# A change to a kernel

A Trainium2 kernel in raw Bass. Each change is traced through the code before it is run; then its result is given, and at the end why.

## The inputs

From the reference program:

~~~python
kernel_name = 'mk_conv_attn_hybrid_d2_conv_nhwc256_r2_672dbb'
~~~

The reference program's inputs, by name, type and shape:

~~~text
x: float32 [4, 32, 32, 128]
L0_conv_v_w: float32 [128, 256]
L0_conv_v_b: float32 [256]
L0_conv_qd_w: float32 [128, 144]
L0_conv_qd_b: float32 [144]
L0_conv_qs_w: float32 [128, 72]
L0_conv_qw_w: float32 [128, 72]
L0_conv_qw_b: float32 [72]
L0_conv_out_w: float32 [256, 128]
L0_conv_out_b: float32 [128]
L0_conv_prior: float32 [1, 1, 1, 1, 9, 2]
L0_conv_dscale: float32 [1, 1, 1, 8, 1, 1]
L1_attn_W_x: float32 [256, 128]
L1_attn_b_x: float32 [256]
L1_attn_W_slice: float32 [32, 32]
L1_attn_b_slice: float32 [32]
L1_attn_W_temp: float32 [1, 32]
L1_attn_b_temp: float32 [1]
L1_attn_W_out: float32 [128, 256]
L1_attn_b_out: float32 [128]
L1_ffn_Wr: float32 [128, 8]
L1_ffn_br: float32 [8]
L1_ffn_ln_g: float32 [8, 128]
L1_ffn_ln_b: float32 [8, 128]
L1_ffn_W1: float32 [8, 128, 512]
L1_ffn_b1: float32 [8, 512]
L1_ffn_W2: float32 [8, 512, 128]
L1_ffn_b2: float32 [8, 128]
~~~

## The kernel

This version passes the check below. Parts that the changes do not touch are left out, as marked.

~~~python
from contextlib import ExitStack
from collections import namedtuple
import concourse.bass as bass
from concourse import mybir
F32 = mybir.dt.float32
I32 = mybir.dt.int32
U32 = mybir.dt.uint32
ALU = mybir.AluOpType
ACT = mybir.ActivationFunctionType
AX = mybir.AxisListType.X
P = 128
B, HH, WW, C = 4, 32, 32, 128
# ... lines 13 to 15 left out
G, GC, K = 8, 32, 9
NI, NU, NV = 2, 2, 3
# ... lines 18 to 32 left out
IMAGES_GROUPS = B * G
# ... lines 34 to 36 left out
TURN_STEPS = G // 2
MAX_SCALE = 6.0
GN_GROUP = 4
HG, S, DH = 4, 32, 32
LOG_NEG_LOG_EPS = 2.625792
EPS = 1e-5
E, HID = 8, 512
HJ = HID // P
EJ = E * HJ
TOP = 2
ROWS = TOP * NT + E - 1
TURNS = (ROWS + 3) // 4
CHUNKS = (0, 8, 16, ROWS)
RING = 4
GROUP_SLOTS = PARTS * len(CHUNK_SETS)
SLOTS = G * GROUP_SLOTS
LAST = IMAGES_GROUPS * GROUP_SLOTS
ALL_CHUNKS = LAST // PARTS
PREP_SLOTS = 22
COLUMN_SLOTS = tuple(range(13, 13 + COLUMN_STEPS))
COLUMN, TURN, SCALE = 4, 30, 40
TURN_PREP = tuple((31 + h, TURN + h) for h in range(TURN_STEPS))
PE_PREP = ((0, 0), (5, 2), (8, 3)) + tuple((COLUMN_SLOTS[c], COLUMN + c) for c in range(COLUMN_STEPS)) + TURN_PREP
ACT_PREP = (((0, 0), (8, 3)) + tuple((COLUMN_SLOTS[c], COLUMN + c) for c in range(1, NT))
            + ((23, SCALE), (27, 27)) + TURN_PREP)
DVE_PREP = (((1, 1), (5, 2), (9, 3), (10, 20), (11, 15))
            + tuple((COLUMN_SLOTS[c], COLUMN + c) for c in range(COLUMN_STEPS))
            + ((24, SCALE), (25, 21), (26, 22), (27, 16), (28, 19), (29, 23)))
SP_PREP = ((23, 11), (35, 12))
TURN_SLOT, JOIN_SLOT = 10, 12
PE_STEPS = {9: ("turn_tn",), 11: ("temps",), 16: ("logits0",), 17: ("logits1",), 18: ("logits2",), 19: ("logits3",),
            21: ("turn_e0",), 23: ("turn_e1",), 25: ("sums",), 26: ("eid",), 27: ("M",), 28: ("out",),
            35: ("turn_xt",), 36: ("router",),
            43: ("ranks",), 44: ("turn_gate",), 45: ("b2",)}
ACT_STEPS = {5: ("std",), 9: ("tnT",), 16: ("logits0",), 17: ("logits1",), 18: ("logits2",), 19: ("logits3", "exp0"),
             21: ("e0", "exp1"), 23: ("e1",), 25: ("sums",), 27: ("M",),
             31: ("std1",), 35: ("xt",), 36: ("std2",), 38: ("exp",), 44: ("gateT",)}
DVE_STEPS = {3: ("stats",), 6: ("normalise",), 8: ("bout",), 11: ("temps",), 12: ("recip0",), 14: ("recip1",),
             16: ("logits0",), 17: ("logits1", "max0"), 18: ("logits2",), 19: ("logits3", "max1"),
# ... lines 76 to 81 stand in the diff
TURN_ROWS_SLOTS = (61, 61, 62, 62, 63, 63)
LAST_TURN_SLOTS = (61, 62, 65, 69, 73, 77)
TILE_SLOTS = tuple(range(64, 88))
PICK_SLOT, PICK_SLOTS = 89, 12
ADD_SLOT, ADD_SLOTS = 101, 5
# ... lines 87 to 95 stand in the diff
EVENTS = """
constants_made small_constants conv_weights_loaded weights_loaded x_first_loaded x_rest_loaded
conv_consts weights_turned ffn_turned turned_copied ln_cols_copied setup_done weights_joined joined_copied
biases_joined own_wait
x_transposed x_copied out_bias_added gn_chain channel_stats group_mean spread group_var group_std normalised
differenced columns_summed columns_biased values_copied sigmoid_done position_chain edges_taken edge_chain
weights_ready
rows_turned rows_copied values_stored rows_stored
rows_even rows_odd values_even values_odd
x_away x_within x_ready y_away y_within y_ready a_summed a_taken a_lifted out_summed out_copied
projected conv_added
ln_chain ln_stats ln_std ln_recip tile_normalised tn_turned tnT_copied
temps_summed scale_chain rtemp_ready bout_added logits_summed logits_biased logits_done
max_chain max_done exp_done norm_chain scale_done e_turned e_copied diagonal_made slice_sums sums_copied
eid_summed bdE_done M_summed M_copied
attn_out attn_added en_chain en_stats1 en_std1 en_stats2 en_std2 en_ready
xn_ready xt_turned xt_copied router_summed router_chain exp_ready gate_chain gate_done gate_turned
# ... lines 113 to 119 stand in the diff
    slot = n % SLOTS
    return slot % 2 == 1 and (n < SLOTS or 8 < slot < 56)
LIFTED = [0]
for _n in range(LAST):
    LIFTED.append(LIFTED[-1] + lifted(_n))
def prep_steps(table, slot):
    return [(b, step) for b in range(1, B) for when, step in table if PREP_SLOTS * (b - 1) + when == slot]
def turn_of(b, slot):
    slots = TURN_ROWS_SLOTS if b < B - 1 else LAST_TURN_SLOTS
# ... lines 129 to 134 stand in the diff
    return LATE_PICK_SLOT if b == LATE else PICK_SLOT
def add_slot(b):
    return LATE_ADD_SLOT if b == LATE else ADD_SLOT
def works(b, slot):
    return [(image, at) for image, at in ((b - 2, slot + SLOTS), (b - 1, slot)) if image >= 0]
def tail_works(slot):
    return [(B - 1, slot + TAIL_FIRST), (LATE, slot + SLOTS)]
def last_of(table, slot):
    return [step for when, step in table if when < slot][-1:]
def share_of(slot, first, slots, count):
    at = slot - first
    return range(count * at // slots, count * (at + 1) // slots) if 0 <= at < slots else range(0)
def conv_attn_moe(nc, t_in, out):
    x_d = t_in["x"].rearrange("b h w c -> (b h w) c").rearrange("(b t p) c -> b p t c", t=NT, p=P)
    out_d = out.rearrange("b h w c -> (b h w) c").rearrange("(b t p) c -> b p t c", t=NT, p=P)
    with ExitStack() as ctx:
        def sb(name, shape, dt=F32):
            return ctx.enter_context(nc.sbuf_tensor(name, shape, dt))
        def sem(name):
            return ctx.enter_context(nc.semaphore(name))
        s = namedtuple("Events", EVENTS.split())(*[sem(n) for n in EVENTS.split()])
        rows_loaded = (s.rows_even, s.rows_odd)
        values_loaded = (s.values_even, s.values_odd)
        rows_dram = nc.dram_tensor("set_rows", [B, P, G * KINDS * SETS], F32, kind="Internal").ap()
        sorted_dram = nc.dram_tensor("sorted_rows", [ROWS * P, C], F32, kind="Internal").ap()
        expert_dram = nc.dram_tensor("expert_rows", [ROWS * P, C], F32, kind="Internal").ap()
        values_dram = nc.dram_tensor("group_values", [B, G, N, GC], F32, kind="Internal").ap()
        ident = sb("ident", [P, P])
        gn_avg = sb("gn_avg", [P, P])
        head_mask = sb("head_mask", [P, P])
        head_pick = sb("head_pick", [P, P])
        wq = sb("wq", [C, COLS])
        wv = sb("wv", [C, G * GC])
        qbias = sb("qbias", [P, COLS])
        vbias = sb("vbias", [P, G * GC])
        prior_b = sb("prior_b", [P, K, 2])
        dscale_b = sb("dscale_b", [P, G])
        outw = sb("outw", [P, G, C])
        outb_b = sb("outb_b", [P, C])
# ... lines 174 to 189 left out
        ring = sb("ring", [P, RING, 2, HID])
# ... lines 191 to 215 left out
        at = [0]
# ... lines 217 to 229 left out
        ring_flat = ring[:, :, :, :].rearrange("p r w n -> p (r w n)")
# ... lines 231 to 248 left out
        at[0] = 0
# ... lines 250 to 262 left out
        at[0] = 0
# ... lines 264 to 272 left out
        at[0] = REGION - ROWS * C - ROWS * P - 2 * HID
# ... lines 274 to 281 left out
        tail_ring = tuple(buffer.rearrange("p (w n) -> p w n", w=2) for buffer in (
# ... lines 283 to 311 left out
        gate2 = sb("gate2", [P, NT, E])
        chosen = sb("chosen", [P, TOP, NT, E])
        marks = sb("marks", [P, NT + 1, E])
        by_two = sb("by_two", [P, NT + 2, E])
        by_four = sb("by_four", [P, NT + 4, E])
        tile_count = sb("tile_count", [P, E])
        first_tile = sb("first_tile", [P, E])
        row_f32 = sb("row_f32", [P, TOP * NT])
        row_no = sb("row_no", [P, 2, TOP * NT], U32)
        reached = sb("reached", [P, ROWS, E + 1])
        owner_f = sb("owner_f", [P, ROWS])
        owner_no = sb("owner_no", [P, 2, ROWS], I32)
        scale_col = sb("scale_col", [P, 2, ROWS])
        shift_col = sb("shift_col", [P, 2, ROWS])
        b1_col = sb("b1_col", [P, 2, ROWS, HJ])
        g_w = sb("g_w", [P, 2, TOP, NT])
        rl = sb("rl", [P, NT, E])
        top_v = sb("top_v", [P, NT, 8])
        top_i = sb("top_i", [P, NT, 8], U32)
        top_f = sb("top_f", [P, NT, 2])
        g_d = sb("g_d", [P, NT])
        g_e = sb("g_e", [P, NT])
        g_den = sb("g_den", [P, NT])
        ps = ctx.enter_context(nc.psum_tensor("ps", [P, 8, 512], F32))
        def grid_of(bank):
            return ps[:, bank, 512 - GRID:512]
        def units_of(bank):
            return ps[:, bank + 1, 512 - GRID:512]
        PRODUCT_BANK = (4, 0, 2, 4, 0, 2, 4, 0, 2, 0)
        POSITIONS_MADE, EARLY_CLEAR, TURN_CLEAR, EDGE_CLEAR, ALL_MADE = 9, 10, 13, 14, 22
        def pcol(bank, t):
            return ps[:, bank + t // 4, (t % 4) * P:(t % 4 + 1) * P]
        def two(bank):
            return ps[:, bank:bank + 2, :].rearrange("p a n -> p (a n)")
        def image(b):
            return x_tok[:, b * NT:(b + 1) * NT, :]
        def bank_of(b, use):
            return 6 if b < B - 1 else (4, 2, 0)[use % 3]
        def hidden_bank(b, i):
# ... lines 351 to 362 stand in the diff
            return slice(32 * j, 32 * j + E), t % 4
        def prep_bank(b, c):
            return 6 if b else 6 - 2 * (c % 2)
        def turn_bank(b, h):
            return 6 if b else 6 - 2 * h
        def project_bank(ig):
            return 6 if ig < IMAGES_GROUPS - 1 else 4
        def rows_of(ig):
            return rowstage[:, ig, :, :] if ig < 2 else rw[:, ig % 2, :, :]
        def wait_rows(eng, ig):
            if ig < 2:
                eng.wait_ge(s.rows_copied, 1)
            else:
                eng.wait_ge(rows_loaded[ig % 2], 16 * (ig // 2))
        def chunk_of(ch):
            cc = ch % len(CHUNK_SETS)
            return ch // len(CHUNK_SETS), CHUNK_FIRST[cc], CHUNK_SETS[cc]
        def wait_taken(eng, slots):
            eng.wait_ge(s.a_taken, slots - LIFTED[slots])
            if LIFTED[slots]:
                eng.wait_ge(s.a_lifted, LIFTED[slots])
        def first_column(n):
            at = n % GROUP_SLOTS
            return NV * sum(sum(PAIRS, ())[:at]), NV * PAIRS[at // PARTS][at % PARTS]
        def own_wait(eng):
            eng.sem_inc(s.own_wait, 1)
        block = ctx.enter_context(nc.Block())
        loads = {"conv": 0, "rest": 0}
        @block.sync
        def _(sp):
            def load(dst, src, which="rest"):
                loads[which] += 1
                sp.dma_start(dst, src).then_inc(s.weights_loaded if which == "rest" else s.conv_weights_loaded, 16)
            def bc(ap, n, rows=P):
                return ap.rearrange("(o n) -> o n", o=1).broadcast_to([rows, n])
            def load_conv_weights():
                nk = G * K
                load(wd_raw, t_in["L0_conv_qd_w"], "conv")
                load(wq[:, 2 * nk:3 * nk], t_in["L0_conv_qs_w"], "conv")
# ... lines 402 to 412 left out
                sp.wait_ge(s.constants_made, EARLY_CLEAR)
                load(vbias[0:1, :], bc(t_in["L0_conv_v_b"], G * GC, 1), "conv")
            def load_other_weights():
# ... lines 416 to 431 left out
                load(wr[:, :], t_in["L1_ffn_Wr"])
                load(br_b[:, :], bc(t_in["L1_ffn_br"], E))
                for j in range(NT // 4):
                    load(b2[32 * j:32 * j + E, :], t_in["L1_ffn_b2"])
                sp.wait_ge(s.sort_consts, 5)
                sp.dma_start(sorted_dram.rearrange("(i p) c -> p i c", p=P),
                             zeros[:, :].rearrange("p (o c) -> p o c", o=1).broadcast_to([P, ROWS, C]))\
                  .then_inc(s.rows_zeroed, 16)
            def store_values(b):
                sp.wait_ge(s.columns_biased, COLUMN_STEPS * b + 1)
                sp.wait_ge(s.values_copied, (NT - 1) * (b + 1))
                for g in range(G):
                    sp.dma_start(values_dram[b][g].rearrange("(t p) c -> p t c", p=P),
                                 v_sb[:, :, g * GC:(g + 1) * GC]).then_inc(s.values_stored, 16)
            def store_rows(b):
                sp.wait_ge(s.rows_copied, TURN_STEPS * (b + 1))
                sp.dma_start(rows_dram[b], rowstage.rearrange("p g r n -> p (g r n)")).then_inc(s.rows_stored, 16)
            def load_rows_of(ig):
                b, g = ig // G, ig % G
                if ig == 2 or g == 0:
                    sp.wait_ge(s.rows_stored, 16 * (b + 1))
                if ig >= 4:
                    sp.wait_ge(s.x_away, len(CHUNK_SETS) * (ig - 1))
                    sp.wait_ge(s.y_ready, NU * len(CHUNK_SETS) * (ig - 1))
                sp.dma_start(rw[:, ig % 2, :, :].rearrange("p r n -> p (r n)"),
                             rows_dram[b][:, g * KINDS * SETS:(g + 1) * KINDS * SETS])\
                  .then_inc(rows_loaded[ig % 2], 16)
            def load_values(ig):
                b, g = ig // G, ig % G
                if g == 0:
                    sp.wait_ge(s.values_stored, 16 * G * (b + 1))
                if ig >= 2:
                    sp.wait_ge(s.out_summed, ig - 1)
                for j in range(4):
                    sp.dma_start(vd[j * GRID:(j + 1) * GRID, ig % 2, :, :].rearrange("p x c -> p (x c)"),
                                 values_dram[b][g].rearrange("(y x) c -> y (x c)", x=GRID))\
                      .then_inc(values_loaded[ig % 2], 16)
            def store_image(b):
# ... lines 470 to 488 stand in the diff
                    sp.dma_start(resident[:, e, 0, :], t_in["L1_ffn_W1"][e]).then_inc(s.experts_resident, 16)
                    sp.dma_start(resident[:, e, 1, :].rearrange("p (j d) -> p j d", j=HJ),
                                 t_in["L1_ffn_W2"][e].rearrange("(j p) d -> p j d", p=P))\
                      .then_inc(s.experts_resident, 16)
            def load_rows(b):
                sp.wait_ge(s.rows_sorted, 16 * TOP * NT * (b + 1))
                if b and b < B - 1:
                    sp.wait_ge(s.expert_stored, 16 * 3 * b)
                for q in range(3):
                    sp.dma_start(row_chunk(b, q),
                                 sorted_dram.rearrange("(i p) c -> p i c", p=P)[:, CHUNKS[q]:CHUNKS[q + 1], :])\
                      .then_inc(tiles_loaded[q], 16)
            def store_rows_out(b, q):
                sp.wait_ge(s.expert_copied, ROWS * b + CHUNKS[q + 1])
                if b:
# ... lines 504 to 509 stand in the diff
                        load_weights(b, i)
# ... lines 511 to 518 stand in the diff
                if slot == (LATE_LAST_SLOT if b == LATE else LAST_SLOT):
                    store_image(b)
            def side(b, slot):
                if b == 0:
                    for image_no, step in prep_steps(SP_PREP, slot):
                        if step == 11:
                            store_values(image_no)
                        else:
                            store_rows(image_no)
                for b_, at in (works(b, slot) if b < B else tail_works(slot)):
                    work(b_, at)
            sp.dma_start(image(0), x_d[0]).then_inc(s.x_first_loaded, 16)
            load_conv_weights()
            for b in range(1, B):
                sp.dma_start(image(b), x_d[b]).then_inc(s.x_rest_loaded, 16)
            load_other_weights()
            store_values(0)
            load_values(0)
            store_rows(0)
            for ig in range(IMAGES_GROUPS):
                b, g = ig // G, ig % G
                if ig + 1 < IMAGES_GROUPS:
                    if ig + 1 >= 2:
                        load_rows_of(ig + 1)
                    load_values(ig + 1)
                for slot in range(g * GROUP_SLOTS, (g + 1) * GROUP_SLOTS):
                    side(b, slot)
            load_experts()
            for slot in range(LAST_SLOT - TAIL_FIRST + 1):
                side(B, slot)
            sp.wait_ge(s.image_stored, 16 * B)
        @block.gpsimd
        def _(pl):
            pl.memset(ident[:, :], 0.0).then_inc(s.constants_made, 1)
            pl.memset(gn_avg[:, :], 1.0 / GN_GROUP).then_inc(s.constants_made, 1)
            pl.wait_ge(s.constants_made, 2)
            pl.affine_select(out=ident[:, :], in_=ident[:, :], compare_op=ALU.not_equal, fill=1.0, base=0,
                             pattern=[[-1, P]], channel_multiplier=1).then_inc(s.constants_made, 1)
            def block_diagonal(m, size, done):
# ... lines 558 to 599 left out
            def sort_rows(b, m):
                c, t = m // NT, m % NT
                if m == 0:
                    pl.wait_ge(s.slots_ready, b + 1)
                    pl.wait_ge(s.xn_ready, b + 1)
# ... lines 605 to 625 left out
            def y_distances(ch):
                ig, first, sets = chunk_of(ch)
                if first == 0:
# ... lines 629 to 631 left out
                pl.tensor_tensor(ysb[:, ch % DEPTH, 0:sets, NU - 1, :],
                                 rows_of(ig)[:, 1, first:first + sets].rearrange("p (s o) -> p s o", o=1)
# ... lines 634 to 636 left out
            def weigh(ch):
                ig, first, sets = chunk_of(ch)
                pl.wait_ge(s.y_within, ch + 1)
                for u in range(NU):
                    pl.tensor_tensor(ysb[:, ch % DEPTH, 0:sets, u, :], ysb[:, ch % DEPTH, 0:sets, NU - 1, :],
                                     rows_of(ig)[:, 2 + u, first:first + sets].rearrange("p (s o) -> p s o", o=1)
# ... lines 643 to 649 left out
            for n in range(LAST):
# ... lines 651 to 656 left out
                side(n // SLOTS, n % SLOTS)
# ... lines 658 to 660 left out
        def _(pe):
            later_steps = [later for slot in range(SLOTS) for later in prep_steps(PE_PREP, slot)]
# ... lines 663 to 715 left out
            def query(bank, t):
                first = 256 * (t // NV) + t % NV
                return pe.matmul(ps[0:SETS, bank, 0:COLS],
                                 xwide[:, first:first + NV * SETS].rearrange("p (s r) -> p s r", r=NV)[:, :, 0],
# ... lines 720 to 775 left out
            def project(ig):
# ... lines 777 to 780 left out
                last.then_inc(s.projected, 1)
# ... lines 782 to 921 left out
                elif step == "router":
                    pe.wait_ge(s.xt_copied, b + 1)
                    for t in range(NT):
                        last = pe.matmul(ps[:, bank_of(b, 17), t * E:(t + 1) * E], xtT[:, t * P:(t + 1) * P], wr[:, :],
                                         start=True, stop=True)
                    last.then_inc(s.router_summed, 1)
                elif step == "ranks":
                    pe.wait_ge(s.gate_done, b + 1)
                    pe.wait_ge(s.sort_consts, 6)
                    bank = bank_of(b, 16)
                    pe.matmul(ps[:, bank, 0:(NT + 1) * E], ones[:, :], by_two[:, 1:NT + 2, :].rearrange("p t e -> p (t e)"),
                              start=True, stop=False, skip_group_check=True)
                    pe.matmul(ps[:, bank, 0:NT * E], earlier[:, :], marks[:, 1:NT + 1, :].rearrange("p t e -> p (t e)"),
                              start=False, stop=True, skip_group_check=True).then_inc(s.ranks_summed, 1)
                elif step == "turn_gate":
                    if woven:
                        pe.wait_ge(s.slots_ready, b + 1)
                    bank = bank_of(b, 18)
                    for t in range(NT):
                        rows, h = gate_strip(t)
                        last = pe.matmul(ps[rows, bank, h * P:(h + 1) * P], gate[:, t, :], ident[:, :], start=True, stop=True)
                    last.then_inc(s.gate_turned, 1)
                elif step == "b2":
                    pe.wait_ge(s.gateT_copied, b + 1)
                    pe.wait_ge(s.slots_ready, b + 1)
                    for t in (0, 4, 1, 5, 2, 6, 3, 7):
                        rows, h = gate_strip(t)
                        last = pe.matmul(pcol(bank_of(b, 19), t), gateT[rows, h, :], b2[rows, :], start=True, stop=True)
                    last.then_inc(s.b2_summed, 1)
            def turn_rows(b, q):
                pe.wait_ge(tiles_loaded[q // 2], 16 * (b + 1))
                pe.wait_ge(s.b2_added, b + 1)
                if q == 0 and b == B - 1:
                    pe.wait_ge(s.hidden_ready, ROWS * b)
                    pe.wait_ge(s.expert_copied, ROWS * b)
                elif q >= 2:
                    pe.wait_ge(s.tiles_scaled, TURNS * b + q - 1)
                for i in range(4 * q, min(4 * q + 4, ROWS)):
                    last = pe.transpose(ps[:, 6 + q % 2, i % 4 * P:(i % 4 + 1) * P], rows_of_tile(b, i), ident[:, :])
# ... lines 961 to 968 stand in the diff
                else:
                    pe.wait_ge(s.tail_weights_copied, i + 1)
                    pe.wait_ge(s.tiles_scaled, TURNS * b + i // 4 + 1)
                    if i >= 4:
                        pe.wait_ge(s.hidden_ready, ROWS * b + i - 3)
                for j in range(HJ):
                    last = pe.matmul(ps[:, hidden_bank(b, i), j * P:(j + 1) * P], ring_part(b, i, 0)[:, j * P:(j + 1) * P],
                                     turned_rows(b, i), start=True, stop=True)
                last.then_inc(s.hidden_summed, 1)
            def finish(b, i):
                pe.wait_ge(s.hidden_ready, ROWS * b + i + 1)
                if b < B - 1:
                    if i:
                        pe.wait_ge(s.expert_copied, ROWS * b + i)
                elif i >= 2:
                    pe.wait_ge(s.expert_copied, ROWS * b + i - 1)
                for j in range(HJ):
                    last = pe.matmul(ps[:, expert_bank(b, i), 0:C], hT[:, i % 2, j, :],
                                     ring_part(b, i, 1)[:, j * P:(j + 1) * P], start=(j == 0), stop=(j == HJ - 1))
                last.then_inc(s.expert_summed, 1)
            def tile(b, i):
                if i < ROWS:
                    hidden(b, i)
                if i:
                    finish(b, i - 1)
            def work(b, slot):
                for step in PE_STEPS.get(slot, ()):
                    attend(b, step)
                for q in turn_of(b, slot):
                    turn_rows(b, q)
                for i in tile_of(b, slot):
                    tile(b, i)
            def side(b, slot):
                if b == 0:
                    for image_no, step in prep_steps(PE_PREP, slot):
                        prepare(image_no, step)
                    if slot == TURN_SLOT:
                        turn_weights()
                    if slot == JOIN_SLOT:
# ... lines 1008 to 1014 left out
            for n in range(LAST):
                ig, at = n // GROUP_SLOTS, n % GROUP_SLOTS
                b, g, slot, ch = ig // G, ig % G, n % SLOTS, n // PARTS
# ... lines 1018 to 1044 left out
            wait_for_banks(B - 1, SLOTS)
            project(IMAGES_GROUPS - 2)
            contract(IMAGES_GROUPS - 1)
            project(IMAGES_GROUPS - 1)
            pe.wait_ge(s.conv_added, IMAGES_GROUPS - 1)
# ... lines 1050 to 1052 left out
        def _(act):
# ... lines 1054 to 1110 left out
            def spread_out(ig):
                act.wait_ge(s.out_summed, ig + 1)
                if ig >= 2:
                    act.wait_ge(s.projected, ig - 1)
# ... lines 1115 to 1120 left out
            def lift(n):
                bank = PRODUCT_BANK[n % GROUP_SLOTS]
                first, m = first_column(n)
                act.wait_ge(s.a_summed, n + 1)
                act.activation(asb[:, :, :, first:first + m].rearrange("p x i m -> p i x m"),
                               ps[:, bank:bank + 2, 0:GRID * m].rearrange("p i (m x) -> p i x m", x=GRID),
                               ACT.Copy).then_inc(s.a_lifted, 1)
            def attend(b, step):
# ... lines 1129 to 1133 left out
                    act.activation(tnT, two(bank_of(b, 0)), ACT.Copy).then_inc(s.tnT_copied, 1)
                elif step[:-1] == "logits":
                    i = int(step[-1])
                    h, c = i // 2, i % 2
                    act.wait_ge(s.logits_summed, 4 * b + i + 1)
                    if b and i == 0 and b < B - 1:
                        act.wait_ge(s.expert_stored, 16 * 3 * b)
                    act.activation(own(b).eT[:, h, c * 512:(c + 1) * 512], ps[:, bank_of(b, 6 + i), :], ACT.Identity,
                                   bias=bslice_col[:, h:h + 1]).then_inc(s.logits_biased, 1)
                elif step in ("exp0", "exp1"):
                    soften(b, int(step[-1]))
                elif step in ("e0", "e1"):
                    h = int(step[-1])
                    act.wait_ge(s.e_turned, 2 * b + h + 1)
                    act.activation(own(b).e_tok[:, :, h * P:(h + 1) * P],
                                   two(bank_of(b, 10 + h)).rearrange("p (t c) -> p t c", t=NT),
                                   ACT.Copy).then_inc(s.e_copied, 1)
                elif step == "sums":
                    act.wait_ge(s.slice_sums, b + 1)
                    act.activation(own(b).sums, ps[:, bank_of(b, 12), 0:2 * P].rearrange("p (h n) -> p h n", h=2),
                                   ACT.Copy).then_inc(s.sums_copied, 1)
                elif step == "M":
                    act.wait_ge(s.M_summed, b + 1)
                    act.wait_ge(s.scale_done, b + 1)
                    for h in range(2):
                        act.activation(own(b).Msb[:, h, :], ps[:, bank_of(b, 13), h * P:(h + 1) * P], ACT.Copy,
                                       scale=a_sc[:, h:h + 1]).then_inc(s.M_copied, 1)
                elif step == "std1":
                    act.wait_ge(s.en_stats1, b + 1)
                    act.activation(f_sd[:, :], norms[:, :, 1], ACT.Sqrt, bias=eps_col[:, :]).then_inc(s.en_std1, 1)
                elif step == "std2":
                    act.wait_ge(s.en_stats2, b + 1)
                    act.activation(f_sd[:, :], norms[:, :, 3], ACT.Sqrt, bias=eps_col[:, :]).then_inc(s.en_std2, 1)
                elif step == "xt":
                    act.wait_ge(s.xt_turned, b + 1)
                    act.activation(xtT, two(bank_of(b, 15)), ACT.Copy).then_inc(s.xt_copied, 1)
                elif step == "exp":
                    act.wait_ge(s.router_chain, (2 * NT + 2) * (b + 1))
                    act.activation(g_e[:, :], g_d[:, :], ACT.Exp).then_inc(s.exp_ready, 1)
# ... lines 1173 to 1178 stand in the diff
                act.wait_ge(s.max_done, 2 * b + h + 1)
                act.activation(own(b).eT[:, h, :], own(b).eT[:, h, :], ACT.Exp, bias=a_nmax[:, h:h + 1],
                               accum_out=a_sum[:, h:h + 1]).then_inc(s.exp_done, 1)
            def gelu(b, i):
                act.wait_ge(s.hidden_summed, ROWS * b + i + 1)
                act.wait_ge(s.columns_ready, b + 1)
                if i >= 2:
                    act.wait_ge(s.expert_summed, ROWS * b + i - 1)
                for j in range(HJ):
                    last = act.activation(hT[:, i % 2, j, :], ps[:, hidden_bank(b, i), j * P:(j + 1) * P], ACT.Gelu,
# ... lines 1189 to 1199 stand in the diff
                        prepare(image_no, step)
                    if slot == TURN_SLOT:
                        turn_weights()
                    if slot == JOIN_SLOT:
                        join_weights()
                for b_, at in (works(b, slot) if b < B else tail_works(slot)):
                    work(b_, at)
            for _, step in ACT_PREP:
                if step < TURN + 2 or step == SCALE:
                    prepare(0, step)
            act.wait_ge(s.small_constants, 7)
            for ch in range(2):
                x_edges(ch)
                for v in range(NV):
                    x_ramp(ch, v)
                prepare(0, TURN + 2 + ch)
            for n in range(LAST):
                ch, part_no = n // PARTS, n % PARTS
                side(n // SLOTS, n % SLOTS)
                if ch + 2 < ALL_CHUNKS:
                    if part_no == 0:
                        x_edges(ch + 2)
                        x_ramp(ch + 2, 0)
                    else:
                        x_ramp(ch + 2, 1)
                        x_ramp(ch + 2, 2)
                if lifted(n):
                    lift(n)
                if n % GROUP_SLOTS == 0 and n:
                    spread_out(n // GROUP_SLOTS - 1)
            spread_out(IMAGES_GROUPS - 1)
            for slot in range(LAST_SLOT - TAIL_FIRST + 1):
                side(B, slot)
        @block.vector
        def _(dve):
            def chain(sem, ins, value):
                ins.then_inc(sem, 1)
                dve.wait_ge(sem, value)
            def along(a, n):
# ... lines 1239 to 1389 left out
            def x_distances(ch, grid):
                ig, first, sets = chunk_of(ch)
                if first == 0:
# ... lines 1393 to 1395 left out
                dve.tensor_tensor(xsb[:, ch % DEPTH, 0:sets, NV - 1, :],
                                  rows_of(ig)[:, 0, first:first + sets].rearrange("p (s o) -> p s o", o=1)
# ... lines 1398 to 1409 left out
            def take(n):
                bank = PRODUCT_BANK[n % GROUP_SLOTS]
                first, m = first_column(n)
# ... lines 1413 to 1415 left out
                dve.tensor_copy(asb[:, :, :, first:first + m].rearrange("p x i m -> p i x m"),
                                ps[:, bank:bank + 2, 0:GRID * m].rearrange("p i (m x) -> p i x m", x=GRID))\
                   .then_inc(s.a_taken, 1)
            def conv_add(ig):
                b = ig // G
                dve.wait_ge(s.projected, ig + 1)
# ... lines 1422 to 1425 left out
            def attend(b, step):
# ... lines 1427 to 1522 left out
                elif step == "normalise2":
# ... lines 1524 to 1528 left out
                    last.then_inc(s.xn_ready, 1)
# ... lines 1530 to 1601 left out
                dve.tensor_copy(row_no[:, b % 2, :], row_f32[:, :]).then_inc(s.slots_ready, 1)
                chain(s.rank_chain, dve.tensor_tensor(reached[:, :, 0:E], along(count[:, 0:ROWS], E),
                                                      across(first_tile[:, :], ROWS), ALU.is_ge), RC * b + 8)
                chain(s.rank_chain, dve.tensor_reduce(owner_f[:, :], reached[:, :, 0:E], AX, ALU.add), RC * b + 9)
                dve.tensor_scalar(owner_no[:, b % 2, :], owner_f[:, :], -1.0, None, ALU.add).then_inc(s.tiles_ready, 1)
            def find_columns(b, step):
                CC = 5
                if step == 0:
                    chain(s.own_chain, dve.tensor_tensor(owner, reached[:, :, 0:E], reached[:, :, 1:E + 1],
                                                         ALU.subtract), CC * b + 1)
                    one = owner_col[:, :, 0, :]
                    chain(s.own_chain, dve.tensor_tensor(one, owner, across(lngT[:, :], ROWS), ALU.mult),
                          CC * b + 2)
                    dve.tensor_reduce(scale_col[:, b % 2, :], one, AX, ALU.add)
                    two_ = owner_col[:, :, 1, :]
                    chain(s.own_chain, dve.tensor_tensor(two_, owner, across(lnbT[:, :], ROWS), ALU.mult),
                          CC * b + 3)
                    chain(s.own_chain, dve.tensor_reduce(shift_col[:, b % 2, :], two_, AX, ALU.add), CC * b + 4)
                elif step == 1:
                    for j in range(HJ):
                        last = dve.tensor_tensor(owner_col[:, :, j, :], owner,
                                                 across(b1_turned[:, :].rearrange("p (e j) -> p e j", j=HJ)[:, :, j],
                                                        ROWS), ALU.mult)
                    chain(s.own_chain, last, CC * b + 5)
                else:
                    dve.tensor_reduce(b1_col[:, b % 2, :, :].rearrange("p i j -> p (i j)"), owner_col
                                      .rearrange("p i j e -> p (i j) e"), AX, ALU.add).then_inc(s.columns_ready, 1)
            def scale_rows(b, q):
                if q == 0:
                    dve.wait_ge(s.columns_ready, b + 1)
                dve.wait_ge(s.tiles_turned, TURNS * b + q + 1)
                for i in range(4 * q, min(4 * q + 4, ROWS)):
                    last = dve.tensor_scalar(turned_rows(b, i), ps[:, 6 + q % 2, i % 4 * P:(i % 4 + 1) * P],
                                             scale_col[:, b % 2, i:i + 1], shift_col[:, b % 2, i:i + 1], ALU.mult, ALU.add)
                last.then_inc(s.tiles_scaled, 1)
            def copy_rows(b, i):
                dve.wait_ge(s.expert_summed, ROWS * b + i + 1)
                dve.tensor_copy(rows_of_tile(b, i), ps[:, expert_bank(b, i), 0:C]).then_inc(s.expert_copied, 1)
            def copy_weights(i):
# ... lines 1641 to 1646 stand in the diff
                dve.tensor_copy(tail_ring[i % RING], resident[:, bass.ds(e, 1), :, :].rearrange("p e w n -> p (e w) n"))\
                   .then_inc(s.tail_weights_copied, 1)
            def add_rows(b, m):
                c, t = m // NT, m % NT
                if m == 0:
                    dve.wait_ge(s.rows_picked, 16 * TOP * NT * (b + 1))
                    dve.wait_ge(s.b2_added, b + 1)
                if c:
                    dve.wait_ge(s.rows_added, TOP * NT * b + t + 1)
                x1 = x_tok[:, b * NT + t, :]
# ... lines 1657 to 1663 stand in the diff
                if b == B - 1 and slot == TAIL_WEIGHT_SLOT:
                    for i in range(RING):
                        copy_weights(i)
                for i in tile_of(b, slot):
                    if i:
                        copy_rows(b, i - 1)
                        if b == B - 1 and i - 1 + RING < ROWS:
                            copy_weights(i - 1 + RING)
                for m in share_of(slot, add_slot(b), ADD_SLOTS, TOP * NT):
                    add_rows(b, m)
            def side(b, slot):
                if b == 0:
                    for image_no, step in prep_steps(DVE_PREP, slot):
                        prepare(image_no, step)
                    if slot == TURN_SLOT:
                        turn_weights()
                    if slot == JOIN_SLOT:
                        join_weights()
                for b_, at in (works(b, slot) if b < B else tail_works(slot)):
                    work(b_, at)
            small_constants()
            for _, step in DVE_PREP:
                prepare(0, step)
                if step == 15:
                    conv_constants()
            x_distances(0, count[:, :])
            y_ramp(0)
            x_distances(1, count[:, :])
            y_ramp(1)
            x_distances(2, count[:, :])
            sort_constants()
            for n in range(LAST):
                ig, at, ch = n // GROUP_SLOTS, n % GROUP_SLOTS, n // PARTS
                side(ig // G, n % SLOTS)
                if at == 0 and ig >= 2 and (ig - 1) % G:
                    conv_add(ig - 2)
                elif at == 2 and ig and ig % G == 0:
                    conv_add(ig - 1)
                if n % PARTS == 0 and ch + 2 < ALL_CHUNKS:
# ... lines 1703 to 1709 left out
            conv_add(IMAGES_GROUPS - 2)
            conv_add(IMAGES_GROUPS - 1)
# ... lines 1712 to 1729 left out
~~~

## The check

Each version is built for the chip and then run in the instruction-level simulator with its race detector on. The run must end, and the outputs must be finite and agree with the reference within bounds. A version can fail by a data race, a semaphore race, a deadlock, NaN or inf, wrong values, a read of memory that it has not written, or a refusal by the build. The simulator fills memory that was never written with NaN and refuses most reads of bytes that still belong to an earlier tile.

## Change 1, to the kernel above

~~~diff
--- before.py
+++ after.py
@@ -76,6 +76,8 @@
              23: ("diagonal",), 25: ("norms",), 26: ("bdE",), 28: ("add",), 29: ("stats1",),
              32: ("normalise1",), 34: ("stats2",), 36: ("top",), 38: ("normalise2",), 40: ("gates",), 43: ("rows",),
              44: ("columns0",), 45: ("b2",), 46: ("columns1",), 47: ("columns2",)}
+ACT_LAST = {**ACT_STEPS, 20: ("exp1",), 19: ("logits3", "exp0"), 21: ("e0",)}
+DVE_LAST = {**DVE_STEPS, 38: (), 41: ("normalise2",)}
 WEIGHT_SLOT = 45
 SORT_SLOT, SORT_SLOTS = 44, 12
 ROW_SLOT = 56
@@ -87,9 +89,9 @@
 LAST_SLOT = ADD_SLOT + ADD_SLOTS
 TAIL_FIRST = 3
 LATE = B - 2
-LATE_SPLIT = 13
-LATE_TILE_SLOTS = tuple(SLOTS + (2 + 38 * i // LATE_SPLIT if i < LATE_SPLIT else 43 + 5 * (i - LATE_SPLIT) // 4)
-                        for i in range(ROWS + 1))
+LATE_WIDE, LATE_AHEAD = 8, 6
+LATE_TILE_SLOTS = tuple(SLOTS + at for at in (2, 9, 10, 11, 16, 25, 26, 33) + tuple(range(40, 40 + ROWS + 1 - 8)))
+LATE_GELU_SLOTS = tuple(SLOTS + at for at in (2, 9, 10, 11, 23, 25, 28, 35) + tuple(range(40, 40 + ROWS + 1 - 8)))
 LATE_PICK_SLOT, LATE_ADD_SLOT, LATE_LAST_SLOT = SLOTS + 58, SLOTS + 74, SLOTS + 84
 TAIL_WEIGHT_SLOT = 57
 assert len(TILE_SLOTS) == ROWS + 1 and len(TURN_ROWS_SLOTS) == TURNS
@@ -113,7 +115,7 @@
 gateT_copied b2_summed b2_added
 sort_consts rows_zeroed own_chain ranks_summed rank_chain slots_ready tiles_ready columns_ready rows_sorted
 tiles_loaded_0 tiles_loaded_1 tiles_loaded_2 tiles_turned tiles_scaled
-ring_0 ring_1 ring_2 ring_3 experts_resident tail_weights_copied
+ring_0 ring_1 ring_2 ring_3 wide_0 wide_1 wide_2 wide_3 experts_resident tail_weights_copied
 hidden_summed hidden_ready expert_summed expert_copied expert_stored rows_picked rows_added image_stored
 """
 def lifted(n):
@@ -129,6 +131,9 @@
     return [q for q in range(TURNS) if slots[q] == slot]
 def tile_slots(b):
     return LATE_TILE_SLOTS if b == LATE else TILE_SLOTS
+def gelu_of(b, slot):
+    slots = LATE_GELU_SLOTS if b == LATE else TILE_SLOTS
+    return [i for i in range(ROWS) if slots[i] == slot]
 def tile_of(b, slot):
     return [i for i in range(ROWS + 1) if tile_slots(b)[i] == slot]
 def pick_slot(b):
@@ -351,12 +356,25 @@
             return 6 if b < B - 1 else i % 4
         def expert_bank(b, i):
             return 7 if b < B - 1 else 4 + i % 2
-        def ring_of(b, i):
-            r = i % RING
-            return r, b * len(range(r, ROWS, RING)) + i // RING + 1
+        ring_loaded = (s.ring_0, s.ring_1, s.ring_2, s.ring_3)
+        wide_loaded = (s.wide_0, s.wide_1, s.wide_2, s.wide_3)
+        def late_place(i):
+            return (i - LATE_WIDE) % (2 * RING)
         def ring_part(b, i, w):
-            return ring[:, i % RING, w, :] if b < B - 1 else tail_ring[i % RING][:, w, :]
-        ring_loaded = (s.ring_0, s.ring_1, s.ring_2, s.ring_3)
+            if b == B - 1:
+                return tail_ring[i % RING][:, w, :]
+            if b == LATE and i >= LATE_WIDE:
+                place = late_place(i)
+                return tail_ring[place][:, w, :] if place < RING else ring[:, place - RING, w, :]
+            return ring[:, i % RING, w, :]
+        def ring_done(b, i):
+            if b == LATE and i >= LATE_WIDE:
+                place, use = late_place(i), (i - LATE_WIDE) // (2 * RING)
+                if place < RING:
+                    return wide_loaded[place], use + 1
+                r = place - RING
+                return ring_loaded[r], LATE * len(range(r, ROWS, RING)) + LATE_WIDE // RING + use + 1
+            return ring_loaded[i % RING], b * len(range(i % RING, ROWS, RING)) + i // RING + 1
         tiles_loaded = (s.tiles_loaded_0, s.tiles_loaded_1, s.tiles_loaded_2)
         def gate_strip(t):
             j = t // 4
@@ -470,19 +488,24 @@
                 sp.wait_ge(s.rows_added, TOP * NT * (b + 1))
                 sp.dma_start(out_d[b], image(b)).then_inc(s.image_stored, 16)
             def load_weights(b, i):
-                r, fills = ring_of(b, i)
+                loaded, fills = ring_done(b, i)
                 if i == 0:
                     sp.wait_ge(s.tiles_ready, b + 1)
-                if i >= RING:
+                if b == LATE and i >= LATE_WIDE:
+                    if late_place(i) < RING:
+                        sp.wait_ge(s.projected, IMAGES_GROUPS)
+                    if i >= LATE_WIDE + RING:
+                        sp.wait_ge(s.expert_summed, ROWS * b + i - 2 * RING + 1)
+                elif i >= RING:
                     sp.wait_ge(s.expert_summed, ROWS * b + i - RING + 1)
                 elif b:
                     sp.wait_ge(s.expert_summed, ROWS * b)
                 e = sp.value_load(owner_no[0:1, b % 2, i:i + 1], min_val=0, max_val=E - 1)
                 sp.dma_start(ring_part(b, i, 0), t_in["L1_ffn_W1"][bass.ds(e, 1), :, :].rearrange("e d h -> d (e h)"))\
-                  .then_inc(ring_loaded[r], 16)
+                  .then_inc(loaded, 16)
                 sp.dma_start(ring_part(b, i, 1).rearrange("p (j d) -> p j d", j=HJ),
                              t_in["L1_ffn_W2"][bass.ds(e, 1), :, :].rearrange("e (j p) d -> p (e j) d", p=P))\
-                  .then_inc(ring_loaded[r], 16)
+                  .then_inc(loaded, 16)
             def load_experts():
                 sp.wait_ge(s.out_summed, IMAGES_GROUPS)
                 for e in range(E):
@@ -504,6 +527,13 @@
                     sp.wait_ge(s.rows_picked, 16 * TOP * NT * b)
                 sp.dma_start(expert_dram.rearrange("(i p) c -> p i c", p=P)[:, CHUNKS[q]:CHUNKS[q + 1], :],
                              row_chunk(b, q)).then_inc(s.expert_stored, 16)
+            def weights_after(b, i):
+                if b == LATE and i >= RING:
+                    first = {RING: LATE_WIDE, LATE_WIDE - 1: LATE_WIDE + RING}.get(i, i + LATE_AHEAD)
+                    last = {RING: LATE_WIDE + RING - 1, RING + 1: 0, RING + 2: 0}.get(i, i + LATE_AHEAD)
+                    return [later for later in range(first, last + 1) if later < ROWS] + \
+                        ([LATE_WIDE - 1] if i == RING else [])
+                return [i - 1 + RING] if i and i - 1 + RING < ROWS else []
             def work(b, slot):
                 if slot == WEIGHT_SLOT and b < B - 1:
                     for i in range(RING):
@@ -511,8 +541,9 @@
                 elif slot == ROW_SLOT:
                     load_rows(b)
                 for i in tile_of(b, slot):
-                    if i and i - 1 + RING < ROWS and b < B - 1:
-                        load_weights(b, i - 1 + RING)
+                    if b < B - 1:
+                        for later in weights_after(b, i):
+                            load_weights(b, later)
                     for q in range(3):
                         if i == CHUNKS[q + 1]:
                             store_rows_out(b, q)
@@ -961,8 +992,8 @@
                 last.then_inc(s.tiles_turned, 1)
             def hidden(b, i):
                 if b < B - 1:
-                    r, fills = ring_of(b, i)
-                    pe.wait_ge(ring_loaded[r], 32 * fills)
+                    loaded, fills = ring_done(b, i)
+                    pe.wait_ge(loaded, 32 * fills)
                     pe.wait_ge(s.tiles_scaled, TURNS * (b + 1))
                     if i:
                         pe.wait_ge(s.hidden_ready, ROWS * b + i)
@@ -1173,6 +1204,7 @@
                 elif step == "gateT":
                     bank = bank_of(b, 18)
                     act.wait_ge(s.gate_turned, b + 1)
+                    act.wait_ge(s.xn_ready, b + 1)
                     act.activation(gateT, ps[:, bank, 0:4 * P].rearrange("p (h n) -> p h n", n=P), ACT.Copy)\
                        .then_inc(s.gateT_copied, 1)
             def soften(b, h):
@@ -1189,11 +1221,10 @@
                                           bias=b1_col[:, b % 2, i, j:j + 1])
                 last.then_inc(s.hidden_ready, 1)
             def work(b, slot):
-                for step in ACT_STEPS.get(slot, ()):
+                for step in (ACT_STEPS if b < B - 1 else ACT_LAST).get(slot, ()):
                     attend(b, step)
-                for i in tile_of(b, slot):
-                    if i < ROWS:
-                        gelu(b, i)
+                for i in gelu_of(b, slot):
+                    gelu(b, i)
             def side(b, slot):
                 if b == 0:
                     for image_no, step in prep_steps(ACT_PREP, slot):
@@ -1641,6 +1672,7 @@
                 if i == 0:
                     dve.wait_ge(s.experts_resident, 16 * 2 * E)
                     dve.wait_ge(s.tiles_ready, B)
+                    dve.wait_ge(s.expert_summed, ROWS * (B - 1))
                 if i >= RING:
                     dve.wait_ge(s.expert_summed, ROWS * (B - 1) + i - RING + 1)
                 e = dve.value_load(owner_no[0:1, (B - 1) % 2, i:i + 1], min_val=0, max_val=E - 1)
@@ -1657,7 +1689,7 @@
                 dve.scalar_tensor_tensor(x1, picked[:, m, :], g_w[:, b % 2, c, t:t + 1], x1, ALU.mult, ALU.add)\
                    .then_inc(s.rows_added, 1)
             def work(b, slot):
-                for step in DVE_STEPS.get(slot, ()):
+                for step in (DVE_STEPS if b < B - 1 else DVE_LAST).get(slot, ()):
                     attend(b, step)
                 for q in turn_of(b, slot):
                     scale_rows(b, q)
~~~

### Trace

1. Hunks in order.
- `ACT_LAST`, `DVE_LAST`: for image 3 only, ACT `exp1` goes from slot 21 to slot 20, and DVE `normalise2` from 38 to 41.
- `LATE_TILE_SLOTS`, `LATE_GELU_SLOTS`: new times for image 2's tiles.
- `EVENTS`: semaphores `wide_0..3`.
- `gelu_of`: separate ACT slot table.
- `late_place`, `ring_part`, `ring_done`: image 2 tiles from 8 on use `tail_ring` places 0..3, then `ring` places 4..7.
- `load_weights`: new waits on `projected` and `expert_summed`.
- `weights_after` and SP `work`: order of late loads.
- PE `hidden`: waits through `ring_done`.
- ACT `gateT`: added wait on `xn_ready`.
- ACT and DVE `work`: table choice, `gelu_of`.
- DVE `copy_weights`: for i == 0, an added wait `expert_summed >= ROWS * (B - 1)`.

2. Constants. 32*32 tokens over 128 give NT = 8, so ROWS = 16 + 8 - 1 = 23. `assert len(TILE_SLOTS) == ROWS + 1` agrees, since 64..87 is 24 entries. LATE = 2. The late table holds 8 entries, then `range(40, 56)`, so 24 in all: i = 8 sits at offset 40, i = 21 at 53, i = 22 at 54, i = 23 at 55.

3. Which fill does each late tile wait for? Tile 8: place 0, `wide_0`, fill 1, 32 counts. Tile 12: place 4, `ring_0`, 2*len(0,4,8,12,16,20) = 12, plus 2 + 0 + 1 = 15. Earlier fills of ring 0 are 12 in images 0 and 1, then image 2 tiles 0 and 4 make 14, so tile 12 is the 15th. Tile 20: use 1, giving 16. For r = 3, `len(range(3,23,4))` = 5, so tile 15 is fill 10 + 3 = 13, after 10 + tiles 3 and 7. Tile 16 is `wide_0` fill 2. The counts match.

4. Are all late tiles loaded once and in order? Slot 45 loads 0..3. SP tile points 1, 2, 3 load 4, 5, 6. At 4 the list is 8..11 then 7. At 5, first = 11 and last = 0, so it is empty; 6 is empty too. At 7 it gives 12, 13; at 8 it gives 14; and so on to 16, which gives 22. Each tile occurs once. Tile 7's own wait, `expert_summed >= 46 + 4`, is met by PE `finish(2, 3)` inside tile 4, which needs only weights 3 and 4. No cycle there.

5. Does a late load overwrite weights in use? Tile 12 goes to `ring[0]`, last used by tile 4; its wait is 46 + 12 - 8 + 1 = 51, reached when tile 4's second matmuls finish. Tile 16 goes to tail place 0 and waits for 55, tile 8 finished. Tile 22 (place 6) waits for 61, tile 14 finished. These are sound, because the count comes from the matmul itself, and matmuls complete in program order by the Trainium skill's TensorE page. The first fill of tail places waits for `projected` at 32. What `tail_ring` overlays is in left-out lines, so the adequacy of that wait cannot be judged.

6. Late gelu slots against tile slots: i = 4 has PE at 16, ACT at 23; i = 6 has 26 and 28; i = 7 has 33 and 35. `gelu(2, 4)` precedes PE's tile 5 partner in no harmful way: tile 5 on PE (25) waits for `hidden_ready` from ACT at 23. PE may stall, yet ACT at 23 needs image 3 steps `e1` whose turn `turn_e1` is PE image 3 slot 23, tail slot 20, which is before 25. ACT's image 3 step 23 is also at tail slot 20. This ordering goes forward.

7. `DVE_LAST` puts `normalise2` at image slot 41, after `gates` at 40. Sorting on Pool waits for `xn_ready`. ACT `gateT` at 44 now waits for `xn_ready`, written by DVE at 41, before DVE's `b2` at 45. Does DVE between 41 and 45 need `gateT`? `rows` (43) and `columns0` (44) follow `ranks`, which waits for `gate_done`. That closes it as far as printed. `exp1` at 20 comes after DVE `max1` at 19, so it closes too.

8. The added wait in `copy_weights`. The call is `if b == B - 1 and slot == TAIL_WEIGHT_SLOT`, with value 57. `tail_works(slot)` returns `[(B - 1, slot + TAIL_FIRST), (LATE, slot + SLOTS)]`. Image 3 at slot 57 is tail slot 54, and image 3's work is run before image 2's in that same slot. So before any late work of tail slot 54, DVE meets `wait_ge(s.expert_summed, 23 * 3 = 69)`.

9. Which PE work gives 69? `expert_summed` rises once per `finish`. The 69th is `finish(2, 22)`, run in `tile(2, 23)` at tail slot 55. For b < B - 1 it has `if i: pe.wait_ge(s.expert_copied, ROWS * b + i)`, here 46 + 22 = 68.

10. What has DVE copied by then? `copy_rows(b, i - 1)` runs at tile i. Through tail slot 53 it has run i = 1..21, thus rows 0..20, making `expert_copied` 46 + 21 = 67. `copy_rows(2, 21)`, the 68th, stands at tile 22, which is tail slot 54, in `work(2, SLOTS + 54)`. That follows `work(3, 57)` on the same in-order queue.

11. The trip in full. PE `finish(2, 21)` needs 67, is met, and makes `expert_summed` 68. `finish(2, 22)` needs 68 copies and has 67. DVE needs 69 sums and has 68, and its next copy is behind its wait. Could another engine raise either? In the printed lines, only PE `finish` raises `expert_summed` and only `copy_rows` raises `expert_copied`. The PE wait cannot be skipped for i = 22.

12. Could the tail loop of DVE differ? Its lines (1712 to 1729) are left out. SP and ACT run `for slot in range(LAST_SLOT - TAIL_FIRST + 1): side(B, slot)`, and DVE's `side` is printed with `tail_works` for b = B. The tile table for image 2 lies past SLOTS, so its copies must come through this path. Before the change the same call waited only for `experts_resident` and `tiles_ready` at i = 0, neither of which needs `copy_rows(2, 21)`. The later `copy_weights(i)` waits for i >= RING come only at image 3's own tiles.

13. Weighing. The cycle between DVE tail slot 54 and PE tail slot 55 is certain on every schedule. The coverage of `tail_ring` overlays by `projected` stays open but shows no printed fault. The forecast is a hang late in the tail, with PE waiting for `expert_copied` 68 and DVE for `expert_summed` 69.

Verdict before the run: it deadlocks (chance of passing: 4 in 100).

### Result

The version deadlocked.

~~~text
DeadlockException: Deadlock detected!
simulate(): machine quiescent with 21 timeline(s) still parked — deadlock:
  Core 0: PE waits for DVE, DVE waits for PE.
  Core 0: PE is stuck at I-15988 (Matmult, kernel.py:1017): expert_copied (Sem231) is 67 and must be >= 68. DVE I-21921 (TensorCopy, kernel.py:1670) would add 1, but comes 20 instructions after I-21857, where DVE is stuck; 24 more instructions would add to it.
  Core 0: DVE is stuck at I-21857 (TensorLoad, kernel.py:1678): expert_summed (Sem230) is 68 and must be >= 69. PE I-15991 (Matmult, kernel.py:1017) would add 1, but comes 3 instructions after I-15988, where PE is stuck; 23 more instructions would add to it.
  Core 0: ACT is stuck at I-18800 (EventSemaphore, just before kernel.py:1220): hidden_summed (Sem228) is 69 and must be >= 70. PE I-16011 (Matmult, kernel.py:1006) would add 1, but comes 19 instructions after I-15988, where PE is stuck; 22 more instructions would add to it.
  Core 0: SP is stuck at I-1566 (EventSemaphore, just before kernel.py:528): expert_copied (Sem231) is 67 and must be >= 69. DVE I-21921 (TensorCopy, kernel.py:1670) would add 1, but comes 20 instructions after I-21857, wher
~~~

## Trying a fix

Steps 8 to 11 found it: DVE waits in `copy_weights` for `expert_summed` 69 (68 reached), ahead of the copy that PE needs for `expert_copied` 68 (67 reached). The new wait set it off; moving `TAIL_WEIGHT_SLOT` behind that copy keeps the full guard on `tail_ring`.

~~~diff
--- before.py
+++ after.py
@@ -94,5 +94,5 @@
 LATE_GELU_SLOTS = tuple(SLOTS + at for at in (2, 9, 10, 11, 23, 25, 28, 35) + tuple(range(40, 40 + ROWS + 1 - 8)))
 LATE_PICK_SLOT, LATE_ADD_SLOT, LATE_LAST_SLOT = SLOTS + 58, SLOTS + 74, SLOTS + 84
-TAIL_WEIGHT_SLOT = 57
+TAIL_WEIGHT_SLOT = 58
 assert len(TILE_SLOTS) == ROWS + 1 and len(TURN_ROWS_SLOTS) == TURNS
 EVENTS = """
~~~

Slot 58 is tail slot 55, so `copy_rows(2, 21)` at tail slot 54 precedes the wait and makes 68. PE then runs `finish(2, 22)` and makes 69 without needing `copy_rows(2, 22)`. Image 3's turns begin at 61 and its tiles at 64, so the four weight copies still come first. The remaining risk is a race over the left-out `tail_ring` overlays, or a fault later in the tail that the hang hid. Chance of passing: 85 in 100.

The patched version passed the check.

The run confirms that, with the slot at 58, the hang is gone and no second fault shows; the patched version was not run on a chip. The patch cures the fault by order alone and keeps the added wait. It gives up the earlier place of image 3's first four weight copies, now one slot later and behind `copy_rows(2, 21)`. By `ring_part`, image 2 last uses the four places of `tail_ring` in tiles 16 to 19, so the first four copies need a guard up to `expert_summed` 66. Whether they also need the last three sums, up to 69, rests on left-out overlay lines, which the run does not settle.

## Why change 1 failed

The deciding rule comes from the code and the message: each queue blocks on a count that only the other can raise. Before the change, slot 57 was safe because `copy_weights(0)` had no wait on `expert_summed`, and image 2 did not load into `tail_ring`. A chip would hang too; the debugging page of the Trainium skill names unsatisfiable semaphore waits as a cause of hangs.

The trace in hindsight. The forecast before the first run was right. Steps 8 to 11 decided it, and they hold. Step 12 rested partly on DVE's tail loop, which is left out; the stop of DVE at that wait settles the doubt. Step 5 left open what `tail_ring` overlays. The patched version keeps the `projected` wait and raised no fault under the check, though the overlay lines remain unprinted. Step 7 closed only as far as the printed lines go.

To carry over. When a wait for another engine's final count is added to an in-order queue, list the work behind it on that queue, in that slot and in later ones, including the order of images within the slot, and check that the other engine needs none of it to reach the count.
